# Second pass rebuilt around eight column-block buffers in the scores memory with the affine step done in PSUM, plus finer start-up waits and one more peeled image iteration

A Trainium2 kernel in raw Bass, reviewed for correctness before it was run.

## The reference

~~~python
import numpy as np
import jax
import jax.numpy as jnp
def _softmax(x, axis=-1):
    return jax.nn.softmax(x, axis=axis)
def _gelu(x):
    return jax.nn.gelu(x, approximate=True)
def _silu(x):
    return jax.nn.silu(x)
def _sigmoid(x):
    return jax.nn.sigmoid(x)
def _layernorm(x, axis=-1, eps=1e-5):
    m = jnp.mean(x, axis=axis, keepdims=True)
    v = jnp.var(x, axis=axis, keepdims=True)
    return (x - m) / jnp.sqrt(v + eps)
def _scatter_add(tgt, idx, src, axis=0):
    return tgt.at[idx].add(src)
def _segment_sum(src, seg, n):
    return jax.ops.segment_sum(src, seg, n)
kernel_name = 'mk_conv_seq_d1_conv_nchw256_5c1ebc'
def setup_inputs(seed: int = 0):
    np.random.seed(seed)
    _w = jnp.asarray
    def _rec_inputs():
        import jax
        import jax.numpy as jnp
        _gk = jax.random.key(seed)
        x = -0.0003929 + 0.9999 * jax.random.normal(jax.random.fold_in(_gk, 1), (16, 256, 64, 64), jnp.float32)
        return x
    x = _rec_inputs()
    def _L0_conv_setup():
        import jax, jax.numpy as jnp
        import numpy as np
        BN_EPS = 1e-05
        def conv1x1(x, w, b):
            return jnp.einsum('bchw,oc->bohw', x, w) + b[None, :, None, None]
        def maxpool2(x):
            b, c, h, w = x.shape
            return x.reshape(b, c, h // 2, 2, w // 2, 2).max(axis=(3, 5))
        key = jax.random.key(seed)
        ks = jax.random.split(key, 11)
        C, IC = (256, 128)
        s = 1.0 / np.sqrt(C)
        si = 1.0 / np.sqrt(IC)
        return {'x': jax.random.normal(ks[0], (16, C, 64, 64), dtype=jnp.float32), 'g_w': jax.random.uniform(ks[1], (IC, C), jnp.float32, -s, s), 'g_b': jax.random.uniform(ks[2], (IC,), jnp.float32, -s, s), 'theta_w': jax.random.uniform(ks[3], (IC, C), jnp.float32, -s, s), 'theta_b': jax.random.uniform(ks[4], (IC,), jnp.float32, -s, s), 'phi_w': jax.random.uniform(ks[5], (IC, C), jnp.float32, -s, s), 'phi_b': jax.random.uniform(ks[6], (IC,), jnp.float32, -s, s), 'W_w': jax.random.uniform(ks[7], (C, IC), jnp.float32, -si, si), 'W_b': jax.random.uniform(ks[8], (C,), jnp.float32, -si, si), 'bn_gamma': jax.random.uniform(ks[9], (C,), jnp.float32, 0.5, 1.5), 'bn_beta': jax.random.uniform(ks[10], (C,), jnp.float32, -0.1, 0.1)}
    _L0_conv_all = _L0_conv_setup()
    _L0_conv_in = {k: v for k, v in _L0_conv_all.items() if k in ('g_w', 'g_b', 'theta_w', 'theta_b', 'phi_w', 'phi_b', 'W_w', 'W_b', 'bn_gamma', 'bn_beta', )}
    del _L0_conv_all
    return {
        "x": x,
        "L0_conv_g_w": _L0_conv_in["g_w"],
        "L0_conv_g_b": _L0_conv_in["g_b"],
        "L0_conv_theta_w": _L0_conv_in["theta_w"],
        "L0_conv_theta_b": _L0_conv_in["theta_b"],
        "L0_conv_phi_w": _L0_conv_in["phi_w"],
        "L0_conv_phi_b": _L0_conv_in["phi_b"],
        "L0_conv_W_w": _L0_conv_in["W_w"],
        "L0_conv_W_b": _L0_conv_in["W_b"],
        "L0_conv_bn_gamma": _L0_conv_in["bn_gamma"],
        "L0_conv_bn_beta": _L0_conv_in["bn_beta"],
    }
def reference(x, L0_conv_g_w, L0_conv_g_b, L0_conv_theta_w, L0_conv_theta_b, L0_conv_phi_w, L0_conv_phi_b, L0_conv_W_w, L0_conv_W_b, L0_conv_bn_gamma, L0_conv_bn_beta):
    import jax
    import jax.numpy as jnp
    def _L0_conv_ref(x, g_w, g_b, theta_w, theta_b, phi_w, phi_b, W_w, W_b, bn_gamma, bn_beta):
        import jax, jax.numpy as jnp
        import numpy as np
        BN_EPS = 1e-05
        def conv1x1(x, w, b):
            return jnp.einsum('bchw,oc->bohw', x, w) + b[None, :, None, None]
        def maxpool2(x):
            b, c, h, w = x.shape
            return x.reshape(b, c, h // 2, 2, w // 2, 2).max(axis=(3, 5))
        b, c, h, w = x.shape
        inter = g_w.shape[0]
        g_x = maxpool2(conv1x1(x, g_w, g_b)).reshape(b, inter, -1).transpose(0, 2, 1)
        theta_x = conv1x1(x, theta_w, theta_b).reshape(b, inter, -1).transpose(0, 2, 1)
        phi_x = maxpool2(conv1x1(x, phi_w, phi_b)).reshape(b, inter, -1)
        f = jnp.einsum('bni,bis->bns', theta_x, phi_x)
        f_div_C = jax.nn.softmax(f, axis=1)
        y = jnp.einsum('bns,bsi->bni', f_div_C, g_x)
        y = y.transpose(0, 2, 1).reshape(b, inter, h, w)
        wy = conv1x1(y, W_w, W_b)
        mean = wy.mean(axis=(0, 2, 3))
        var = ((wy - mean[None, :, None, None]) ** 2).mean(axis=(0, 2, 3))
        wy = (wy - mean[None, :, None, None]) * jax.lax.rsqrt(var + BN_EPS)[None, :, None, None]
        wy = wy * bn_gamma[None, :, None, None] + bn_beta[None, :, None, None]
        return wy + x
    def _gn(v, G=32, eps=1e-5):
        B_, C_, H_, W_ = v.shape
        g = v.reshape(B_, G, C_ // G, H_, W_)
        m = jnp.mean(g, axis=(2, 3, 4), keepdims=True)
        s = jnp.var(g, axis=(2, 3, 4), keepdims=True)
        return ((g - m) / jnp.sqrt(s + eps)).reshape(v.shape)
    def _ln_c(v, eps=1e-6):
        m = jnp.mean(v, axis=1, keepdims=True)
        s = jnp.var(v, axis=1, keepdims=True)
        return (v - m) / jnp.sqrt(s + eps)
    def _ln_t(v, eps=1e-5):
        m = jnp.mean(v, axis=-1, keepdims=True)
        s = jnp.var(v, axis=-1, keepdims=True)
        return (v - m) / jnp.sqrt(s + eps)
    def _to_tokens(v):
        B_, C_, H_, W_ = v.shape
        return v.reshape(B_, C_, H_ * W_).transpose(0, 2, 1)
    def _from_tokens(t, like):
        B_, C_, H_, W_ = like.shape
        return t.transpose(0, 2, 1).reshape(B_, C_, H_, W_)
    x = _L0_conv_ref(x, L0_conv_g_w, L0_conv_g_b, L0_conv_theta_w, L0_conv_theta_b, L0_conv_phi_w, L0_conv_phi_b, L0_conv_W_w, L0_conv_W_b, L0_conv_bn_gamma, L0_conv_bn_beta)
    return x
_drawn_inputs = setup_inputs
def setup_inputs(seed=0):
    import zlib
    import numpy as np
    out = dict(_drawn_inputs(seed))
    spreads = {}
    factors = {}
    for name, (base, spread) in spreads.items():
        noise = np.random.default_rng([zlib.crc32(name.encode()), seed]).standard_normal(out[name].shape)
        drawn = base * np.exp(spread * noise) if base else spread * noise
        out[name] = jnp.asarray(drawn.astype(out[name].dtype))
    for name, factor in factors.items():
        out[name] = (out[name] * factor).astype(out[name].dtype)
    return out
~~~

## The kernel before

This version passed the check below.

Parts that the change does not touch are left out, as marked.

~~~python
from contextlib import ExitStack
import concourse.bass as bass
from concourse import mybir
F32 = mybir.dt.float32
F32R = mybir.dt.float32r
ALU = mybir.AluOpType
ACT = mybir.ActivationFunctionType
AX = mybir.AxisListType
P = 128
NB = 512
BN_EPS = 1e-05
POOL_J = (1, 3, 5, 7)
DVE_X = (0, 1)
def nonlocal_block_kernel(nc, x, wT, biases, g_bias_rows, WT, chan, ident_in, out, y_dram):
    B, C, N = x.shape[0], x.shape[1], x.shape[2]
    CH = C // P
    IC = WT.shape[0]
    K = N // NB
    S = N // 4
    J = S // P
    ROW = 64
    HK = K // 2
    HN = HK * NB
    assert IC == P and C == 2 * P and J == K == 8 and N == K * NB
    NPOOL = len(POOL_J)
    NDVE = J - NPOOL
# ... lines 27 to 29 left out
    with ctx:
        def sb(name, shape, dt=F32):
            return ctx.enter_context(nc.sbuf_tensor(name, shape, dt))
        def ps(name, shape):
            return ctx.enter_context(nc.psum_tensor(name, shape, F32))
        def sem(name):
            return ctx.enter_context(nc.semaphore(name))
# ... lines 37 to 73 left out
        bn_img = sb("bn_img", [P, CH, 2])
        bn_all = sb("bn_all", [P, CH, B, 3])
        tokens = sb("tokens", [P, CH, 1])
        bn_tot = sb("bn_tot", [P, CH, 2])
        bn_tmp = sb("bn_tmp", [P, 8, CH])
        bn_scale = sb("bn_scale", [P, CH])
        bn_shift = sb("bn_shift", [P, CH])
        w_stage = scores[:, 0, 0:CH * 3 * P].rearrange("p (c t i) -> p c t i", c=CH, t=3)
        W_stage = scores[:, 0, 1024:1024 + C]
        QT = 2 * NB
        NQ = N // QT
        x2 = [scores[:, q, 0:CH * QT].rearrange("p (c n) -> p c n", c=CH) for q in range(NQ)]
        y2 = [scores[:, q, CH * QT:CH * QT + QT] for q in range(NQ)]
        o2 = [scores[:, NQ + q, 0:CH * QT].rearrange("p (c n) -> p c n", c=CH) for q in range(NQ)]
        f_ps = ps("f_ps", [P, 4, NB])
        ty_ps = ps("ty_ps", [P, 2, NB])
        t_ps = ty_ps[:, 0, :]
        y_ps = ty_ps[:, 1, :]
        wy_ps = ps("wy_ps", [P, CH, NB])
        pairs = [f_ps[:, 0:2, :], f_ps[:, 2:4, :], ty_ps[:, :, :], wy_ps[:, :, :]]
        w_in = sem("w_in")
        w_split_hi = sem("w_split_hi")
        w_split_lo = sem("w_split_lo")
        x_in = [sem(f"x_in{i}") for i in range(3)]
        y_out = sem("y_out")
        xhi_proj = sem("xhi_proj")
        xhi_theta = sem("xhi_theta")
        xlo_proj = sem("xlo_proj")
        xlo_proj_dve = sem("xlo_proj_dve")
        xlo_theta = sem("xlo_theta")
        theta_half_mm = sem("theta_half_mm")
# ... lines 105 to 127 left out
        p_hi_made = sem("p_hi_made")
        p_lo_dve = sem("p_lo_dve")
        p_lo_pool = sem("p_lo_pool")
        y_copied = sem("y_copied")
        y_hi_made = sem("y_hi_made")
        y_lo_made = sem("y_lo_made")
        bn_done = sem("bn_done")
        bn_img_done = sem("bn_img_done")
        sqrt_done = sem("sqrt_done")
        affine_ready = sem("affine_ready")
        x2_in = [sem(f"x2_in{q}") for q in range(NQ)]
        y2_in = [sem(f"y2_in{q}") for q in range(NQ)]
        out_done = [sem(f"out_done{q}") for q in range(NQ)]
        y2_hi_made = sem("y2_hi_made")
        y2_lo_made = sem("y2_lo_made")
        wy2_mm = sem("wy2_mm")
        wy2_scaled = sem("wy2_scaled")
        x_added = sem("x_added")
        def blk(b, k):
            return b * K + k
        def tile(b, k, j):
            return b * (K * J) + (k * J + j)
# ... lines 150 to 154 left out
        def wait_p_lo(eng, v, k, j):
            if j in POOL_J:
                wait(eng, p_lo_pool, blk(v, k) * NPOOL + (POOL_J.index(j) + 1))
            else:
                wait(eng, p_lo_dve, blk(v, k) * NDVE + (j - sum(q < j for q in POOL_J) + 1))
        def slot(j):
            return j % 4
        ORDER = (0, K - 1) + tuple(range(1, K - 1))
        LOADS = K + K - 2
        BUF = [(i + 1) % 3 if i < K else (i - K) % 3 for i in range(LOADS)]
# ... lines 165 to 167 left out
        HALVED = [former_load(i) in DVE_X for i in range(LOADS)]
        def arrivals(u, n):
            return sum(32 if HALVED[q] else 16 for q in range(n) if BUF[q] == u)
        def wait_x_in(eng, b, i):
            u = BUF[i]
            eng.wait_ge(x_in[u], b * arrivals(u, LOADS) + arrivals(u, i + 1))
        def wait_x_lo(eng, b, i):
            if i < K:
# ... lines 176 to 180 left out
        PLACE = (0, 1, "G", 0, 1, "G", 0, 1)
# ... lines 182 to 186 left out
        def wait_proj_x_free(eng, b, k):
            former = [q for q in range(k) if PLACE[q] == PLACE[k]]
            if former:
                wait(eng, g_mm, blk(b, former[-1] + 1))
                if former[-1] == 0:
                    wait(eng, theta_mm, blk(b, 0) + 1)
            elif not (isinstance(b, int) and b < 2):
                wait(eng, y_mm, tile(b - 1, 0, 0) - (2 if PLACE[k] == 0 else 0))
        def exp_tile(k, j):
            return scores[:, j, k * NB:(k + 1) * NB]
        def f32(ap):
            return ap.bitcast(F32)
        block = ctx.enter_context(nc.Block())
        @block.sync
        def _(sp):
            sp.dma_start(w_stage, wT.rearrange("(c p) t i -> p c t i", p=P)).then_inc(w_in, 16)
            sp.dma_start(W_stage, WT).then_inc(w_in, 16)
            sp.dma_start(bias[:, :], biases).then_inc(w_in, 16)
            sp.dma_start(g_bias[:, :], g_bias_rows).then_inc(w_in, 16)
            sp.dma_start(chans[:, :, :], chan.rearrange("(c p) t -> p c t", p=P)).then_inc(w_in, 16)
            sp.dma_start(ident[:, :], ident_in).then_inc(w_in, 16)
            def load(b, i):
                k = i if i < K else ORDER[i - K + 2]
                cols = slice(k * NB, (k + 1) * NB)
                former = former_load(i)
                if HALVED[i]:
                    sp.wait_ge(xlo_proj, blk(b, former) + 1)
                    sp.dma_start(x_raw[:, BUF[i], 0, :], x_v[b, :, 0, cols]).then_inc(x_in[BUF[i]], 16)
                    sp.wait_ge(xlo_proj_dve, b * len(DVE_X) + (DVE_X.index(former) + 1))
                    sp.dma_start(x_raw[:, BUF[i], 1, :], x_v[b, :, 1, cols]).then_inc(x_in[BUF[i]], 16)
                    return
                if former is not None:
                    wait_x_lo(sp, b, former)
                elif not (isinstance(b, int) and b == 0):
                    wait_x_lo(sp, b - 1, max(q for q in range(LOADS) if BUF[q] == BUF[i]))
                sp.dma_start(x_raw[:, BUF[i], :, :], x_v[b, :, :, cols]).then_inc(x_in[BUF[i]], 16)
            for i in range(LOADS):
                load(0, i)
            with sp.Fori(1, B) as b:
                for i in range(LOADS):
                    load(b, i)
            def load2(b, q):
                if isinstance(b, int) and b == 0:
                    if q == 0:
                        wait_p_lo(sp, B - 1, K - 1, J - 1)
                        sp.wait_ge(p_lo_pool, B * K * NPOOL)
                        sp.wait_ge(p_lo_dve, B * K * NDVE)
                        sp.wait_ge(y_out, 16 * (B * K))
                else:
                    sp.wait_ge(x_added, b * (2 * NQ) + (2 * q - 2 * NQ + 2))
                cols = slice(q * QT, (q + 1) * QT)
                sp.dma_start(y2[q], y_dram[b, :, cols]).then_inc(y2_in[q], 16)
                sp.dma_start(x2[q], x_v[b, :, :, cols]).then_inc(x2_in[q], 16)
            for q in range(NQ):
                load2(0, q)
            with sp.Fori(1, B) as b:
                for q in range(NQ):
                    load2(b, q)
            for q in range(NQ):
                sp.wait_ge(out_done[q], 16 * B)
        @block.tensor
        def _(pe):
            def split_product(acc, parts, start, stop):
                last = None
                n = len(parts)
                for i, (a_hi, a_lo, m_hi, m_lo) in enumerate(parts):
                    nc.tensor.matmul(acc, a_lo, m_hi, start=start and i == 0, stop=False)
                    nc.tensor.matmul(acc, a_hi, m_lo, start=False, stop=False)
                    last = nc.tensor.matmul(acc, a_hi, m_hi, start=False, stop=stop and i == n - 1)
                return last
            def weights(t, x_hi, x_lo):
                return [(w_hi[:, c, t, :], w_lo[:, c, t, :], x_hi[:, c, :], x_lo[:, c, :]) for c in range(CH)]
            def project(b, k):
                wait_x_lo(pe, b, k)
                bank = 2 * (k % 2)
                if k < 2:
                    wait(pe, f_stored, tile(b, 0, 0) - (2 - 2 * k) if not isinstance(b, int) or b else 0)
                else:
                    wait(pe, phi_pooled, blk(b, k - 1))
                    wait(pe, g_pooled, blk(b, k - 1))
                x_hi, x_lo = proj_x(k)
                split_product(f_ps[:, bank, :], weights(1, x_hi, x_lo), True, True).then_inc(phi_mm, 1)
                split_product(f_ps[:, bank + 1, :], weights(2, x_hi, x_lo), True, True).then_inc(g_mm, 1)
            def transpose_g(b, k):
                wait(pe, g_pooled, blk(b, k) + 1)
                if k:
                    wait(pe, gT_copied, blk(b, k))
                elif not (isinstance(b, int) and b < 2):
                    wait(pe, y_copied, blk(b - 1, 0))
                nc.tensor.matmul(y_ps[:, 0:P], g_raw[:, k % 2, :], ident[:, :], start=True, stop=True,
                                 is_transpose=True).then_inc(gT_mm, 1)
            def theta_early(b, k):
                wait(pe, th_lo_made, blk(b, k))
                x_hi, x_lo = proj_x(ORDER[k])
                split_product(t_ps, weights(0, x_hi, x_lo), True, True).then_inc(theta_mm, 1)
            def theta_half(b, k, c):
                wait(pe, xlo_theta, b * (2 * (K - 2)) + (2 * (k - 2) + c + 1))
                if c == 0:
                    wait(pe, th_lo_made, blk(b, k))
                split_product(t_ps, [(w_hi[:, c, 0, :], w_lo[:, c, 0, :], xm_hi[:, :], xm_lo[:, :])],
                              c == 0, c == CH - 1).then_inc(theta_mm if c == CH - 1 else theta_half_mm, 1)
            def score(b, k, j):
                if j == 0:
                    wait(pe, th_lo_made, blk(b, k) + 1)
                if k == 0:
                    wait(pe, phi_lo_made, blk(b, j) + 1)
                    if j in (0, 2):
                        wait(pe, g_pooled, blk(b, K - 1 + j // 2))
                if k or j >= 4:
                    wait(pe, f_stored, tile(b, k, j) - 3)
                cols = slice(j * P, (j + 1) * P)
                split_product(f_ps[:, j % 4, :], [(phi_hi[:, cols], phi_lo[:, cols], th_hi[:, :], th_lo[:, :])],
                              True, True).then_inc(f_mm, 1)
            def attend(v, k, j):
                if k % HK == 0:
                    wait(pe, gn_lo_made, v * (2 * J) + (k // HK * J + j + 1))
                if j == 0:
                    wait(pe, y_copied, blk(v, k))
                    if k == 0 and not (isinstance(v, int) and v == B - 1):
                        wait(pe, gT_copied, blk(v + 2, 0))
                wait_p_lo(pe, v, k, j)
                s = slot(j)
                split_product(y_ps[:, :], [(gn_hi[:, j, :], gn_lo[:, j, :], ring_hi[:, s, :], ring_lo[:, s, :])],
                              j == 0, j == J - 1).then_inc(y_mm, 1)
            def output_conv(v, k):
                wait(pe, y_lo_made, blk(v, k) + 1)
                wait(pe, bn_done, blk(v, k))
                for c in range(CH):
                    cols = slice(c * P, (c + 1) * P)
                    last = split_product(wy_ps[:, c, :], [(W_hi[:, cols], W_lo[:, cols], y_hi[:, :], y_lo[:, :])],
                                         True, True)
                last.then_inc(wy_mm, 1)
            def projections(b, v=None):
                for k in range(K):
                    project(b, k)
# ... lines 322 to 327 left out
                transpose_g(b, K - 1)
            def main(b=None, v=None):
                for k in range(K):
                    for s in range(J + 2):
# ... lines 332 to 336 left out
                            if k == 0 and s == 3:
                                attend(v, k, 0)
                                attend(v, k, 1)
                            elif s >= (4 if k == 0 else 2):
                                attend(v, k, s - 2)
                        if b is not None and s == J and 1 <= k < K - 1:
                            theta_half(b, k + 1, 1)
                    if v is not None and k:
                        output_conv(v, k - 1)
            pe.wait_ge(w_split_lo, 2)
            projections(0)
            main(0)
            projections(1)
            with pe.Fori(1, B - 1) as b:
                main(b, b - 1)
                projections(b + 1, b - 1)
            main(B - 1, B - 2)
            output_conv(B - 2, K - 1)
            main(None, B - 1)
            output_conv(B - 1, K - 1)
            def output_conv2(b, q):
                pe.wait_ge(y2_lo_made, b * NQ + (q + 1))
                for c in range(CH):
                    m = 2 * q + c
                    if not (isinstance(b, int) and b == 0 and m < 4):
                        pe.wait_ge(wy2_scaled, b * (2 * NQ) + (m - 3))
                    for h in range(2):
                        cols = slice(c * P, (c + 1) * P)
                        s = 2 * (q % 2) + h
                        last = split_product(pairs[m % 4][:, h, :],
                                             [(W_hi[:, cols], W_lo[:, cols], ring_hi[:, s, :], ring_lo[:, s, :])],
                                             True, True)
                    last.then_inc(wy2_mm, 1)
            pe.wait_ge(bn_done, B * K)
            pe.wait_ge(f_stored, tile(B, 0, 0))
            pe.wait_ge(y_copied, B * K)
            pe.wait_ge(th_lo_made, B * K)
            for q in range(NQ):
                output_conv2(0, q)
            with pe.Fori(1, B) as b:
                for q in range(NQ):
                    output_conv2(b, q)
        @block.scalar
        def _(act):
            def exp_half(b, h, j):
                if j == 0:
                    wait(act, max_made, 2 * b + (h + 1))
                    wait(act, factor_made, b)
                cols = scores[:, j, h * HN:(h + 1) * HN]
                nc.scalar.activation(cols, cols, ACT.Exp, bias=neg_max[:, h, j:j + 1],
                                     accum_out=half_sum[:, h, j:j + 1]).then_inc(exp_done, 1)
            def exp_hi(v, k, j):
# ... lines 389 to 398 left out
                else:
                    wait(act, y_mm, tile(v, k, j) - 3)
                nc.scalar.activation(ring_hi[:, slot(j), :], exp_tile(k, j), ACT.Identity).then_inc(p_hi_made, 1)
            def theta_x_hi(b, k, c):
                i = K + k - 2
# ... lines 404 to 406 left out
                else:
                    wait(act, theta_half_mm, b * (K - 2) + (k - 1))
                nc.scalar.activation(xm_hi[:, :], x_raw[:, BUF[i], c, :], ACT.Identity).then_inc(xhi_theta, 1)
            def theta_hi(b, k):
                wait(act, theta_mm, blk(b, k) + 1)
                wait(act, f_mm, tile(b, k, 0))
                nc.scalar.activation(th_hi[:, :], t_ps, ACT.Identity, bias=bias[:, 0:1]).then_inc(th_hi_made, 1)
            def copy_y(v, k):
                wait(act, y_mm, tile(v, k, J))
                wait(act, y_out, v * (16 * K) + 16 * k)
                wait(act, y_lo_made, blk(v, k))
                nc.scalar.copy(y32[:, :], y_ps).then_inc(y_copied, 1)
                act.wait_ge(y_copied, blk(v, k) + 1)
                wait(act, wy_mm, blk(v, k))
                nc.scalar.activation(y_hi[:, :], y32[:, :], ACT.Identity).then_inc(y_hi_made, 1)
                act.dma_start(y_dram[v, :, ORDER[k] * NB:(ORDER[k] + 1) * NB], y32[:, :]).then_inc(y_out, 16)
            def scaled_g_hi(v, h, j):
                if j == 0:
                    wait(act, factor_made, v + 1)
                    if h == 0 and not (isinstance(v, int) and v == B - 1):
                        wait(act, g_mm, blk(v + 1, 2 + max(q for q in range(K) if PLACE[q] == "G")) - 1)
                wait(act, y_mm, tile(v, HK - 1, j) + 1 if h else tile(v - 1, K - 1, j) + 1
                     if not (isinstance(v, int) and v == 0) else 0)
                nc.scalar.activation(gn_hi[:, j, :], gT[:, par(v), j, :], ACT.Identity,
                                     scale=factor[:, h, j:j + 1]).then_inc(gn_hi_made, 1)
            def split_weights():
                act.wait_ge(w_in, 16 * 6)
                nc.scalar.activation(w_hi[:, :, :, :], w_stage, ACT.Identity).then_inc(w_split_hi, 1)
                nc.scalar.activation(W_hi[:, :], W_stage, ACT.Identity).then_inc(w_split_hi, 1)
            def softmax_corrections(e):
                wait(act, shift_made, 2 * e + 2)
                nc.scalar.activation(corr[:, :, :], shift_h[:, :, :], ACT.Exp).then_inc(corr_made, 1)
            def projections(b, e=None):
                if e is not None:
                    softmax_corrections(e)
                    exp_half(e, 1, 0)
                    exp_half(e, 1, 1)
                for k in range(K):
                    wait(act, phi_pooled, blk(b, k) + 1)
                    nc.scalar.activation(phi_hi[:, k * P:(k + 1) * P], phi_raw[:, k % 2, :], ACT.Identity,
                                         bias=bias[:, 1:2]).then_inc(phi_hi_made, 1)
                    if k == 0:
                        theta_hi(b, 0)
# ... lines 450 to 453 left out
            def start_attending(v):
                for j in range(4):
                    exp_hi(v, 0, j)
                for j in range(J):
                    scaled_g_hi(v, 0, j)
            def main(b=None, v=None):
                for k in range(K):
                    for j in range(J):
# ... lines 462 to 475 left out
                        if k == HK - 1:
                            scaled_g_hi(v, 1, J - 1)
                        copy_y(v, k)
                    if b is not None and k < K - 2:
                        theta_x_hi(b, k + 2, 0)
            split_weights()
            projections(0)
            main(0)
            projections(1, 0)
            with act.Fori(1, B - 1) as b:
                main(b, b - 1)
                projections(b + 1, b)
            main(B - 1, B - 2)
            softmax_corrections(B - 1)
            for j in range(J):
                exp_half(B - 1, 1, j)
            start_attending(B - 1)
            main(None, B - 1)
            act.wait_ge(bn_img_done, 2 * B + 1)
            nc.scalar.activation(bn_tmp[:, 1, :], bn_tmp[:, 0, :], ACT.Sqrt).then_inc(sqrt_done, 1)
            def y2_hi(b, q):
                act.wait_ge(y2_in[q], b * 16 + 16)
                if not (isinstance(b, int) and b == 0 and q < 2):
                    act.wait_ge(wy2_mm, b * (2 * NQ) + (2 * q - 2))
                s = 2 * (q % 2)
                nc.scalar.activation(ring_hi[:, s:s + 2, :], y2[q].rearrange("p (h n) -> p h n", h=2),
                                     ACT.Identity).then_inc(y2_hi_made, 1)
            def scale_shift(b, q):
                for c in range(CH):
                    m = 2 * q + c
                    act.wait_ge(wy2_mm, b * (2 * NQ) + (m + 1))
                    if c == 0 and not (isinstance(b, int) and b == 0):
                        act.wait_ge(out_done[q], b * 16)
                    nc.scalar.activation(o2[q][:, c, :].rearrange("p (h n) -> p h n", h=2), pairs[m % 4],
                                         ACT.Identity, bias=bn_shift[:, c:c + 1],
                                         scale=bn_scale[:, c:c + 1]).then_inc(wy2_scaled, 1)
            def store(b, q):
                act.wait_ge(x_added, b * (2 * NQ) + (2 * q + 2))
                act.dma_start(out_v[b, :, :, q * QT:(q + 1) * QT], o2[q]).then_inc(out_done[q], 16)
            def second(b, first=False, last=False):
                for q in range(NQ):
                    if q < NQ - 1:
                        y2_hi(b, q + 1)
                    elif not last:
                        y2_hi(b + 1, 0)
                    scale_shift(b, q)
                    if q:
                        store(b, q - 1)
                    elif not first:
                        store(b - 1, NQ - 1)
            y2_hi(0, 0)
            act.wait_ge(affine_ready, 1)
            second(0, first=True)
            with act.Fori(1, B - 1) as b:
                second(b)
            second(B - 1, last=True)
            store(B - 1, NQ - 1)
        @block.vector
        def _(dve):
            def low_of_weights():
                dve.wait_ge(w_split_hi, 2)
                nc.vector.tensor_tensor(w_lo[:, :, :, :], w_stage, f32(w_hi[:, :, :, :]),
                                        ALU.subtract).then_inc(w_split_lo, 1)
                nc.vector.tensor_tensor(W_lo[:, :], W_stage, f32(W_hi[:, :]), ALU.subtract).then_inc(w_split_lo, 1)
                nc.vector.memset(tokens[:, :, :], float(N)).then_inc(w_split_lo, 1)
                dve.wait_ge(w_split_lo, 3)
            def proj_x_hi(b, k):
                wait_x_in(dve, b, k)
                wait_proj_x_free(dve, b, k)
                hi, lo = proj_x(k)
                nc.vector.tensor_copy(hi, x_raw[:, BUF[k], :, :]).then_inc(xhi_proj, 1)
                if k in DVE_X:
                    wait(dve, xhi_proj, blk(b, k) + 1)
                    nc.vector.tensor_tensor(lo[:, 1, :], x_raw[:, BUF[k], 1, :], f32(hi[:, 1, :]),
                                            ALU.subtract).then_inc(xlo_proj_dve, 1)
            def pool_phi_g(b, k):
                bank = 2 * (k % 2)
# ... lines 553 to 565 left out
            def phi_low(b, k):
# ... lines 567 to 569 left out
                nc.vector.scalar_tensor_tensor(phi_lo[:, cols], phi_raw[:, k % 2, :], bias[:, 1:2],
                                               f32(phi_hi[:, cols]), ALU.add, ALU.subtract).then_inc(phi_lo_made, 1)
            def copy_gT(b, k):
                wait(dve, gT_mm, blk(b, k) + 1)
                nc.vector.tensor_tensor(gT[:, par(b), k, :], y_ps[:, 0:P], g_bias[:, :],
                                        ALU.add).then_inc(gT_copied, 1)
            def theta_lo(b, k):
                wait(dve, th_hi_made, blk(b, k) + 1)
                nc.vector.scalar_tensor_tensor(th_lo[:, :], t_ps, bias[:, 0:1], f32(th_hi[:, :]),
                                               ALU.add, ALU.subtract).then_inc(th_lo_made, 1)
            def store_f(b, k, j, v):
                wait(dve, f_mm, tile(b, k, j) + 1)
# ... lines 582 to 587 left out
            def exp_lo(v, k, j):
# ... lines 589 to 591 left out
                nc.vector.tensor_tensor(ring_lo[:, slot(j), :], exp_tile(k, j), f32(ring_hi[:, slot(j), :]),
                                        ALU.subtract).then_inc(p_lo_dve, 1)
            def half_max(b, h):
                wait(dve, f_stored, tile(b, (h + 1) * HK, 0))
                wait(dve, exp_done, b * (2 * J))
                wait(dve, shift_made, b * 2)
                nc.vector.tensor_reduce(neg_max[:, h, :], block_max[:, :, h * HK:(h + 1) * HK], AX.X, ALU.max,
                                        negate=True).then_inc(max_made, 1)
            def max_shift(b):
                wait(dve, max_made, 2 * b + 2)
# ... lines 602 to 605 left out
                for h in range(2):
                    last = nc.vector.tensor_tensor(shift_h[:, h, :], neg_all[:, :], neg_max[:, h, :], ALU.subtract)
                last.then_inc(shift_made, 1)
            def softmax_factors(b):
                wait(dve, exp_done, (b + 1) * (2 * J))
# ... lines 611 to 614 left out
                wait(dve, chain, 3 * b + 1)
                nc.vector.tensor_tensor(total[:, :], part_sum[:, 0, :], part_sum[:, 1, :], ALU.add).then_inc(chain, 1)
                wait(dve, chain, 3 * b + 2)
                nc.vector.reciprocal(inv_total[:, :], total[:, :]).then_inc(chain, 1)
                wait(dve, chain, 3 * b + 3)
                for h in range(2):
                    last = nc.vector.tensor_tensor(factor[:, h, :], corr[:, h, :], inv_total[:, :], ALU.mult)
                last.then_inc(factor_made, 1)
            def scaled_g_lo(v, h, j):
                if j == 0:
                    wait(dve, factor_made, v + 1)
                wait(dve, gn_hi_made, v * (2 * J) + (h * J + j + 1))
                nc.vector.scalar_tensor_tensor(gn_lo[:, j, :], gT[:, par(v), j, :], factor[:, h, j:j + 1],
                                               f32(gn_hi[:, j, :]), ALU.mult, ALU.subtract).then_inc(gn_lo_made, 1)
            def y_low(v, k):
                wait(dve, y_hi_made, blk(v, k) + 1)
                nc.vector.tensor_tensor(y_lo[:, :], y32[:, :], f32(y_hi[:, :]),
                                        ALU.subtract).then_inc(y_lo_made, 1)
            def block_stats(v, k):
                wait(dve, wy_mm, blk(v, k) + 1)
                if k == 0:
                    wait(dve, bn_img_done, 2 * v)
                for c in range(CH):
                    last = nc.vector.bn_stats(bn_blk[:, c, k, :], wy_ps[:, c, :])
                last.then_inc(bn_done, 1)
            def image_stats(v):
                wait(dve, bn_done, blk(v, K))
                nc.vector.tensor_scalar(bn_all[:, :, bass.ds(v, 1), 0], tokens[:, :, :], 1.0, None, ALU.mult)
                for c in range(CH):
                    last = nc.vector.bn_aggr(bn_img[:, c, :], bn_blk[:, c, :, :])
                last.then_inc(bn_img_done, 1)
                wait(dve, bn_img_done, 2 * v + 1)
                nc.vector.tensor_copy(bn_all[:, :, bass.ds(v, 1), 1], bn_img[:, :, 0:1])
                nc.vector.tensor_scalar(bn_all[:, :, bass.ds(v, 1), 2], bn_img[:, :, 1:2], float(N), None,
                                        ALU.mult).then_inc(bn_img_done, 1)
            def projections(b, e=None, v=None):
                proj_x_hi(b, 0)
                if e is not None:
# ... lines 653 to 679 left out
            def start_attending(v):
                exp_lo(v, 0, 0)
                softmax_factors(v)
            def main(b=None, v=None):
                for k in range(K):
                    for j in range(J):
# ... lines 686 to 702 left out
                    if v is not None and k == HK - 1:
                        scaled_g_lo(v, 1, J - 2)
                        scaled_g_lo(v, 1, J - 1)
                    if b is not None and k == HK - 1:
                        half_max(b, 0)
            low_of_weights()
            projections(0)
            main(0)
            projections(1, 0)
            with dve.Fori(1, B - 1) as b:
                main(b, b - 1)
                projections(b + 1, b, b - 1)
            main(B - 1, B - 2)
            half_max(B - 1, 1)
            max_shift(B - 1)
            y_low(B - 2, K - 1)
            block_stats(B - 2, K - 2)
            block_stats(B - 2, K - 1)
            image_stats(B - 2)
# ... lines 722 to 735 left out
            var_eps, root, guess, mean_all, tmp, tmp2 = (bn_tmp[:, i, :] for i in range(6))
            nc.vector.tensor_scalar(var_eps, bn_tot[:, :, 1], BN_EPS, None, ALU.add).then_inc(bn_img_done, 1)
            dve.wait_ge(sqrt_done, 1)
            link(nc.vector.reciprocal(guess, root))
            link(nc.vector.tensor_tensor(tmp, guess, guess, ALU.mult))
            link(nc.vector.tensor_tensor(tmp2, tmp, var_eps, ALU.mult))
            link(nc.vector.tensor_scalar(tmp, tmp2, -0.5, 1.5, ALU.mult, ALU.add))
            link(nc.vector.tensor_tensor(tmp2, guess, tmp, ALU.mult))
            link(nc.vector.tensor_tensor(bn_scale[:, :], tmp2, chans[:, :, 1], ALU.mult))
            link(nc.vector.tensor_tensor(mean_all, bn_tot[:, :, 0], chans[:, :, 0], ALU.add))
            link(nc.vector.tensor_tensor(tmp, chans[:, :, 0], mean_all, ALU.subtract))
            link(nc.vector.tensor_tensor(tmp2, tmp, bn_scale[:, :], ALU.mult))
            nc.vector.tensor_tensor(bn_shift[:, :], tmp2, chans[:, :, 2], ALU.add).then_inc(affine_ready, 1)
            def y2_lo(b, q):
                dve.wait_ge(y2_hi_made, b * NQ + (q + 1))
                s = 2 * (q % 2)
                nc.vector.tensor_tensor(ring_lo[:, s:s + 2, :], y2[q].rearrange("p (h n) -> p h n", h=2),
                                        f32(ring_hi[:, s:s + 2, :]), ALU.subtract).then_inc(y2_lo_made, 1)
            def add_x(b, q):
                dve.wait_ge(x2_in[q], b * 16 + 16)
                for c in range(CH):
                    dve.wait_ge(wy2_scaled, b * (2 * NQ) + (2 * q + c + 1))
                    nc.vector.tensor_tensor(o2[q][:, c, :], o2[q][:, c, :], x2[q][:, c, :],
                                            ALU.add).then_inc(x_added, 1)
            def second(b, last):
                for q in range(NQ):
                    if q < NQ - 1:
                        y2_lo(b, q + 1)
                    elif not last:
                        y2_lo(b + 1, 0)
                    add_x(b, q)
            y2_lo(0, 0)
            second(0, False)
            with dve.Fori(1, B - 1) as b:
                second(b, False)
            second(B - 1, True)
        @block.gpsimd
        def _(pool):
            def proj_x_lo(b, k):
                hi, lo = proj_x(k)
                wait(pool, xhi_proj, blk(b, k) + 1)
                for c in range(1 if k in DVE_X else CH):
                    last = nc.gpsimd.tensor_tensor(lo[:, c, :], x_raw[:, BUF[k], c, :], f32(hi[:, c, :]), ALU.subtract)
                last.then_inc(xlo_proj, 1)
            def theta_x_lo(b, k, c):
                wait(pool, xhi_theta, b * (2 * (K - 2)) + (2 * (k - 2) + c + 1))
                nc.gpsimd.tensor_tensor(xm_lo[:, :], x_raw[:, BUF[K + k - 2], c, :], f32(xm_hi[:, :]),
                                        ALU.subtract).then_inc(xlo_theta, 1)
            def projections(b):
                for k in range(K):
                    proj_x_lo(b, k)
            def main(b=None, v=None):
                for k in range(K):
                    for n, j in enumerate(POOL_J):
                        if v is not None:
                            wait(pool, p_hi_made, tile(v, k, j) + 1)
                            nc.gpsimd.tensor_tensor(ring_lo[:, slot(j), :], exp_tile(k, j),
                                                    f32(ring_hi[:, slot(j), :]),
                                                    ALU.subtract).then_inc(p_lo_pool, 1)
                        if b is not None and 1 <= k < K - 1:
                            if n == 0:
                                theta_x_lo(b, k + 1, 0)
                            if n == 2:
                                theta_x_lo(b, k + 1, 1)
            projections(0)
            main(0)
            projections(1)
            with pool.Fori(1, B - 1) as b:
                main(b, b - 1)
                projections(b + 1)
            main(B - 1, B - 2)
            main(None, B - 1)
def kernel(**inputs):
    import numpy as np
    import concourse.bacc as bacc
    from concourse import mybir as mb
    from concourse.bass_utils import run_bass_kernel_spmd as run
    def arr(name):
        return np.asarray(inputs[name])
    x = np.ascontiguousarray(arr("x"))
    B, C, H, W = x.shape
# ... lines 817 to 826 left out
    IC = arrays["WT_dram"].shape[0]
    nc = bacc.Bacc("TRN2", target_bir_lowering=False, num_devices=1)
    args = [nc.dram_tensor(n, a.shape, mb.dt.from_np(a.dtype), kind="ExternalInput").ap() for n, a in arrays.items()]
    out = nc.dram_tensor("out_dram", (B, C, H * W), mb.dt.float32, kind="ExternalOutput").ap()
    y = nc.dram_tensor("y_dram", (B, IC, H * W), mb.dt.float32).ap()
# ... lines 832 to 835 left out
~~~

## The change

The second pass (output convolution, batch-norm affine, residual add) now uses eight buffers, each laid over one column block of `scores`. Its first loads can therefore start while the last image is still being attended. The affine result stays in PSUM and the residual add writes into the x buffer, which is then stored, so no separate output buffer is needed. At start-up, the first x loads go ahead of `W_stage`, `chans` and the later x blocks, with their own semaphores. Image 1 is peeled out of the dynamic loops on the four compute queues.

~~~diff
--- before.py
+++ after.py
@@ -81,18 +81,23 @@
         w_stage = scores[:, 0, 0:CH * 3 * P].rearrange("p (c t i) -> p c t i", c=CH, t=3)
         W_stage = scores[:, 0, 1024:1024 + C]
         QT = 2 * NB
         NQ = N // QT
-        x2 = [scores[:, q, 0:CH * QT].rearrange("p (c n) -> p c n", c=CH) for q in range(NQ)]
-        y2 = [scores[:, q, CH * QT:CH * QT + QT] for q in range(NQ)]
-        o2 = [scores[:, NQ + q, 0:CH * QT].rearrange("p (c n) -> p c n", c=CH) for q in range(NQ)]
+        NBUF = K
+        IMGS = NBUF // NQ
+        ROUNDS = B // IMGS
+        assert B % IMGS == 0 and CH * 2 + 2 <= J
+        x2 = [[scores[:, 2 * c:2 * c + 2, n * NB:(n + 1) * NB] for c in range(CH)] for n in range(NBUF)]
+        y2 = [scores[:, 2 * CH:2 * CH + 2, n * NB:(n + 1) * NB] for n in range(NBUF)]
         f_ps = ps("f_ps", [P, 4, NB])
         ty_ps = ps("ty_ps", [P, 2, NB])
         t_ps = ty_ps[:, 0, :]
         y_ps = ty_ps[:, 1, :]
         wy_ps = ps("wy_ps", [P, CH, NB])
         pairs = [f_ps[:, 0:2, :], f_ps[:, 2:4, :], ty_ps[:, :, :], wy_ps[:, :, :]]
         w_in = sem("w_in")
+        ident_arrived = sem("ident_arrived")
+        W_arrived = sem("W_arrived")
         w_split_hi = sem("w_split_hi")
         w_split_lo = sem("w_split_lo")
         x_in = [sem(f"x_in{i}") for i in range(3)]
         y_out = sem("y_out")
@@ -134,11 +139,11 @@
         bn_done = sem("bn_done")
         bn_img_done = sem("bn_img_done")
         sqrt_done = sem("sqrt_done")
         affine_ready = sem("affine_ready")
-        x2_in = [sem(f"x2_in{q}") for q in range(NQ)]
-        y2_in = [sem(f"y2_in{q}") for q in range(NQ)]
-        out_done = [sem(f"out_done{q}") for q in range(NQ)]
+        x2_in = [sem(f"x2_in{n}") for n in range(NBUF)]
+        y2_in = [sem(f"y2_in{n}") for n in range(NBUF)]
+        out_done = [sem(f"out_done{n}") for n in range(NBUF)]
         y2_hi_made = sem("y2_hi_made")
         y2_lo_made = sem("y2_lo_made")
         wy2_mm = sem("wy2_mm")
         wy2_scaled = sem("wy2_scaled")
@@ -199,13 +204,10 @@
         block = ctx.enter_context(nc.Block())
         @block.sync
         def _(sp):
             sp.dma_start(w_stage, wT.rearrange("(c p) t i -> p c t i", p=P)).then_inc(w_in, 16)
-            sp.dma_start(W_stage, WT).then_inc(w_in, 16)
             sp.dma_start(bias[:, :], biases).then_inc(w_in, 16)
             sp.dma_start(g_bias[:, :], g_bias_rows).then_inc(w_in, 16)
-            sp.dma_start(chans[:, :, :], chan.rearrange("(c p) t -> p c t", p=P)).then_inc(w_in, 16)
-            sp.dma_start(ident[:, :], ident_in).then_inc(w_in, 16)
             def load(b, i):
                 k = i if i < K else ORDER[i - K + 2]
                 cols = slice(k * NB, (k + 1) * NB)
                 former = former_load(i)
@@ -219,32 +221,39 @@
                     wait_x_lo(sp, b, former)
                 elif not (isinstance(b, int) and b == 0):
                     wait_x_lo(sp, b - 1, max(q for q in range(LOADS) if BUF[q] == BUF[i]))
                 sp.dma_start(x_raw[:, BUF[i], :, :], x_v[b, :, :, cols]).then_inc(x_in[BUF[i]], 16)
-            for i in range(LOADS):
+            load(0, 0)
+            sp.dma_start(ident[:, :], ident_in).then_inc(ident_arrived, 16)
+            load(0, 1)
+            sp.dma_start(W_stage, WT).then_inc(W_arrived, 16)
+            sp.dma_start(chans[:, :, :], chan.rearrange("(c p) t -> p c t", p=P)).then_inc(W_arrived, 16)
+            for i in range(2, LOADS):
                 load(0, i)
             with sp.Fori(1, B) as b:
                 for i in range(LOADS):
                     load(b, i)
-            def load2(b, q):
-                if isinstance(b, int) and b == 0:
-                    if q == 0:
-                        wait_p_lo(sp, B - 1, K - 1, J - 1)
-                        sp.wait_ge(p_lo_pool, B * K * NPOOL)
-                        sp.wait_ge(p_lo_dve, B * K * NDVE)
-                        sp.wait_ge(y_out, 16 * (B * K))
+            def load2(t, n):
+                if isinstance(t, int) and t == 0:
+                    sp.wait_ge(p_lo_pool, (blk(B - 1, n) + 1) * NPOOL)
+                    sp.wait_ge(p_lo_dve, (blk(B - 1, n) + 1) * NDVE)
                 else:
-                    sp.wait_ge(x_added, b * (2 * NQ) + (2 * q - 2 * NQ + 2))
+                    sp.wait_ge(out_done[n], t * (16 * CH))
+                b = t * IMGS + n // NQ
+                q = n % NQ
                 cols = slice(q * QT, (q + 1) * QT)
-                sp.dma_start(y2[q], y_dram[b, :, cols]).then_inc(y2_in[q], 16)
-                sp.dma_start(x2[q], x_v[b, :, :, cols]).then_inc(x2_in[q], 16)
-            for q in range(NQ):
-                load2(0, q)
-            with sp.Fori(1, B) as b:
-                for q in range(NQ):
-                    load2(b, q)
-            for q in range(NQ):
-                sp.wait_ge(out_done[q], 16 * B)
+                sp.dma_start(y2[n], y_dram[b, :, cols].rearrange("p (h n) -> p h n", h=2)).then_inc(y2_in[n], 16)
+                for c in range(CH):
+                    sp.dma_start(x2[n][c], x_v[b, :, c, cols].rearrange("p (h n) -> p h n", h=2)).then_inc(x2_in[n], 16)
+            sp.wait_ge(y_out, 16 * (IMGS * K))
+            for n in range(NBUF):
+                load2(0, n)
+            sp.wait_ge(y_out, 16 * (B * K))
+            with sp.Fori(1, ROUNDS) as t:
+                for n in range(NBUF):
+                    load2(t, n)
+            for n in range(NBUF):
+                sp.wait_ge(out_done[n], ROUNDS * (16 * CH))
         @block.tensor
         def _(pe):
             def split_product(acc, parts, start, stop):
                 last = None
@@ -342,41 +351,44 @@
                         if b is not None and s == J and 1 <= k < K - 1:
                             theta_half(b, k + 1, 1)
                     if v is not None and k:
                         output_conv(v, k - 1)
-            pe.wait_ge(w_split_lo, 2)
+            pe.wait_ge(w_split_lo, 1)
+            pe.wait_ge(ident_arrived, 16)
             projections(0)
             main(0)
             projections(1)
-            with pe.Fori(1, B - 1) as b:
+            main(1, 0)
+            projections(2, 0)
+            with pe.Fori(2, B - 1) as b:
                 main(b, b - 1)
                 projections(b + 1, b - 1)
             main(B - 1, B - 2)
             output_conv(B - 2, K - 1)
             main(None, B - 1)
             output_conv(B - 1, K - 1)
-            def output_conv2(b, q):
-                pe.wait_ge(y2_lo_made, b * NQ + (q + 1))
+            def output_conv2(t, n):
+                pe.wait_ge(y2_lo_made, t * NBUF + (n + 1))
                 for c in range(CH):
-                    m = 2 * q + c
-                    if not (isinstance(b, int) and b == 0 and m < 4):
-                        pe.wait_ge(wy2_scaled, b * (2 * NQ) + (m - 3))
+                    m = CH * n + c
+                    if not (isinstance(t, int) and t == 0 and m < 4):
+                        pe.wait_ge(x_added, t * (CH * NBUF) + (m - 3))
                     for h in range(2):
                         cols = slice(c * P, (c + 1) * P)
-                        s = 2 * (q % 2) + h
+                        s = 2 * (n % 2) + h
                         last = split_product(pairs[m % 4][:, h, :],
                                              [(W_hi[:, cols], W_lo[:, cols], ring_hi[:, s, :], ring_lo[:, s, :])],
                                              True, True)
                     last.then_inc(wy2_mm, 1)
             pe.wait_ge(bn_done, B * K)
             pe.wait_ge(f_stored, tile(B, 0, 0))
             pe.wait_ge(y_copied, B * K)
             pe.wait_ge(th_lo_made, B * K)
-            for q in range(NQ):
-                output_conv2(0, q)
-            with pe.Fori(1, B) as b:
-                for q in range(NQ):
-                    output_conv2(b, q)
+            for n in range(NBUF):
+                output_conv2(0, n)
+            with pe.Fori(1, ROUNDS) as t:
+                for n in range(NBUF):
+                    output_conv2(t, n)
         @block.scalar
         def _(act):
             def exp_half(b, h, j):
                 if j == 0:
@@ -429,10 +441,11 @@
                      if not (isinstance(v, int) and v == 0) else 0)
                 nc.scalar.activation(gn_hi[:, j, :], gT[:, par(v), j, :], ACT.Identity,
                                      scale=factor[:, h, j:j + 1]).then_inc(gn_hi_made, 1)
             def split_weights():
-                act.wait_ge(w_in, 16 * 6)
+                act.wait_ge(w_in, 16 * 3)
                 nc.scalar.activation(w_hi[:, :, :, :], w_stage, ACT.Identity).then_inc(w_split_hi, 1)
+                act.wait_ge(W_arrived, 16 * 2)
                 nc.scalar.activation(W_hi[:, :], W_stage, ACT.Identity).then_inc(w_split_hi, 1)
             def softmax_corrections(e):
                 wait(act, shift_made, 2 * e + 2)
                 nc.scalar.activation(corr[:, :, :], shift_h[:, :, :], ACT.Exp).then_inc(corr_made, 1)
@@ -481,9 +494,11 @@
             split_weights()
             projections(0)
             main(0)
             projections(1, 0)
-            with act.Fori(1, B - 1) as b:
+            main(1, 0)
+            projections(2, 1)
+            with act.Fori(2, B - 1) as b:
                 main(b, b - 1)
                 projections(b + 1, b)
             main(B - 1, B - 2)
             softmax_corrections(B - 1)
@@ -492,51 +507,52 @@
             start_attending(B - 1)
             main(None, B - 1)
             act.wait_ge(bn_img_done, 2 * B + 1)
             nc.scalar.activation(bn_tmp[:, 1, :], bn_tmp[:, 0, :], ACT.Sqrt).then_inc(sqrt_done, 1)
-            def y2_hi(b, q):
-                act.wait_ge(y2_in[q], b * 16 + 16)
-                if not (isinstance(b, int) and b == 0 and q < 2):
-                    act.wait_ge(wy2_mm, b * (2 * NQ) + (2 * q - 2))
-                s = 2 * (q % 2)
-                nc.scalar.activation(ring_hi[:, s:s + 2, :], y2[q].rearrange("p (h n) -> p h n", h=2),
-                                     ACT.Identity).then_inc(y2_hi_made, 1)
-            def scale_shift(b, q):
+            def y2_hi(t, n):
+                act.wait_ge(y2_in[n], t * 16 + 16)
+                if not (isinstance(t, int) and t == 0 and n < 2):
+                    act.wait_ge(wy2_mm, t * (CH * NBUF) + CH * (n - 1))
+                s = 2 * (n % 2)
+                nc.scalar.activation(ring_hi[:, s:s + 2, :], y2[n], ACT.Identity).then_inc(y2_hi_made, 1)
+            def scale_shift(t, n):
                 for c in range(CH):
-                    m = 2 * q + c
-                    act.wait_ge(wy2_mm, b * (2 * NQ) + (m + 1))
-                    if c == 0 and not (isinstance(b, int) and b == 0):
-                        act.wait_ge(out_done[q], b * 16)
-                    nc.scalar.activation(o2[q][:, c, :].rearrange("p (h n) -> p h n", h=2), pairs[m % 4],
-                                         ACT.Identity, bias=bn_shift[:, c:c + 1],
+                    m = CH * n + c
+                    act.wait_ge(wy2_mm, t * (CH * NBUF) + (m + 1))
+                    nc.scalar.activation(pairs[m % 4], pairs[m % 4], ACT.Identity, bias=bn_shift[:, c:c + 1],
                                          scale=bn_scale[:, c:c + 1]).then_inc(wy2_scaled, 1)
-            def store(b, q):
-                act.wait_ge(x_added, b * (2 * NQ) + (2 * q + 2))
-                act.dma_start(out_v[b, :, :, q * QT:(q + 1) * QT], o2[q]).then_inc(out_done[q], 16)
-            def second(b, first=False, last=False):
-                for q in range(NQ):
-                    if q < NQ - 1:
-                        y2_hi(b, q + 1)
+            def store(t, n):
+                b = t * IMGS + n // NQ
+                q = n % NQ
+                act.wait_ge(x_added, t * (CH * NBUF) + (CH * n + CH))
+                for c in range(CH):
+                    act.dma_start(out_v[b, :, c, q * QT:(q + 1) * QT].rearrange("p (h n) -> p h n", h=2),
+                                  x2[n][c]).then_inc(out_done[n], 16)
+            def second(t, first=False, last=False):
+                for n in range(NBUF):
+                    if n < NBUF - 1:
+                        y2_hi(t, n + 1)
                     elif not last:
-                        y2_hi(b + 1, 0)
-                    scale_shift(b, q)
-                    if q:
-                        store(b, q - 1)
+                        y2_hi(t + 1, 0)
+                    scale_shift(t, n)
+                    if n:
+                        store(t, n - 1)
                     elif not first:
-                        store(b - 1, NQ - 1)
+                        store(t - 1, NBUF - 1)
             y2_hi(0, 0)
             act.wait_ge(affine_ready, 1)
             second(0, first=True)
-            with act.Fori(1, B - 1) as b:
-                second(b)
-            second(B - 1, last=True)
-            store(B - 1, NQ - 1)
+            with act.Fori(1, ROUNDS - 1) as t:
+                second(t)
+            second(ROUNDS - 1, last=True)
+            store(ROUNDS - 1, NBUF - 1)
         @block.vector
         def _(dve):
             def low_of_weights():
-                dve.wait_ge(w_split_hi, 2)
+                dve.wait_ge(w_split_hi, 1)
                 nc.vector.tensor_tensor(w_lo[:, :, :, :], w_stage, f32(w_hi[:, :, :, :]),
                                         ALU.subtract).then_inc(w_split_lo, 1)
+                dve.wait_ge(w_split_hi, 2)
                 nc.vector.tensor_tensor(W_lo[:, :], W_stage, f32(W_hi[:, :]), ALU.subtract).then_inc(w_split_lo, 1)
                 nc.vector.memset(tokens[:, :, :], float(N)).then_inc(w_split_lo, 1)
                 dve.wait_ge(w_split_lo, 3)
             def proj_x_hi(b, k):
@@ -708,9 +724,11 @@
             low_of_weights()
             projections(0)
             main(0)
             projections(1, 0)
-            with dve.Fori(1, B - 1) as b:
+            main(1, 0)
+            projections(2, 1, 0)
+            with dve.Fori(2, B - 1) as b:
                 main(b, b - 1)
                 projections(b + 1, b, b - 1)
             main(B - 1, B - 2)
             half_max(B - 1, 1)
@@ -745,31 +763,31 @@
             link(nc.vector.tensor_tensor(mean_all, bn_tot[:, :, 0], chans[:, :, 0], ALU.add))
             link(nc.vector.tensor_tensor(tmp, chans[:, :, 0], mean_all, ALU.subtract))
             link(nc.vector.tensor_tensor(tmp2, tmp, bn_scale[:, :], ALU.mult))
             nc.vector.tensor_tensor(bn_shift[:, :], tmp2, chans[:, :, 2], ALU.add).then_inc(affine_ready, 1)
-            def y2_lo(b, q):
-                dve.wait_ge(y2_hi_made, b * NQ + (q + 1))
-                s = 2 * (q % 2)
-                nc.vector.tensor_tensor(ring_lo[:, s:s + 2, :], y2[q].rearrange("p (h n) -> p h n", h=2),
-                                        f32(ring_hi[:, s:s + 2, :]), ALU.subtract).then_inc(y2_lo_made, 1)
-            def add_x(b, q):
-                dve.wait_ge(x2_in[q], b * 16 + 16)
+            def y2_lo(t, n):
+                dve.wait_ge(y2_hi_made, t * NBUF + (n + 1))
+                s = 2 * (n % 2)
+                nc.vector.tensor_tensor(ring_lo[:, s:s + 2, :], y2[n], f32(ring_hi[:, s:s + 2, :]),
+                                        ALU.subtract).then_inc(y2_lo_made, 1)
+            def add_x(t, n):
+                dve.wait_ge(x2_in[n], t * (16 * CH) + 16 * CH)
                 for c in range(CH):
-                    dve.wait_ge(wy2_scaled, b * (2 * NQ) + (2 * q + c + 1))
-                    nc.vector.tensor_tensor(o2[q][:, c, :], o2[q][:, c, :], x2[q][:, c, :],
-                                            ALU.add).then_inc(x_added, 1)
-            def second(b, last):
-                for q in range(NQ):
-                    if q < NQ - 1:
-                        y2_lo(b, q + 1)
+                    m = CH * n + c
+                    dve.wait_ge(wy2_scaled, t * (CH * NBUF) + (m + 1))
+                    nc.vector.tensor_tensor(x2[n][c], pairs[m % 4], x2[n][c], ALU.add).then_inc(x_added, 1)
+            def second(t, last=False):
+                for n in range(NBUF):
+                    if n < NBUF - 1:
+                        y2_lo(t, n + 1)
                     elif not last:
-                        y2_lo(b + 1, 0)
-                    add_x(b, q)
+                        y2_lo(t + 1, 0)
+                    add_x(t, n)
             y2_lo(0, 0)
-            second(0, False)
-            with dve.Fori(1, B - 1) as b:
-                second(b, False)
-            second(B - 1, True)
+            second(0)
+            with dve.Fori(1, ROUNDS - 1) as t:
+                second(t)
+            second(ROUNDS - 1, last=True)
         @block.gpsimd
         def _(pool):
             def proj_x_lo(b, k):
                 hi, lo = proj_x(k)
@@ -799,9 +817,11 @@
                                 theta_x_lo(b, k + 1, 1)
             projections(0)
             main(0)
             projections(1)
-            with pool.Fori(1, B - 1) as b:
+            main(1, 0)
+            projections(2)
+            with pool.Fori(2, B - 1) as b:
                 main(b, b - 1)
                 projections(b + 1)
             main(B - 1, B - 2)
             main(None, B - 1)
~~~

## The check

The check is the build for the chip, then a run in the instruction-level simulator with its race detector on. The run must end, and the outputs must be finite and agree with the reference within bounds. The ways it can end:

A. it passes
B. a data race: two accesses to the same memory (SBUF, PSUM or DRAM) that nothing orders, a PSUM bank conflict among them
C. a semaphore race: a wait that different increments can meet, or an increment or clear that is not ordered with a wait and can change what the wait sees
D. deadlock or hang: instructions wait on each other for ever, whether the build finds the cycle, the simulator stops, or the run times out
E. NaN or inf turns up in an output or on the way
F. wrong values: finite, but they differ from the reference by more than the check allows
G. a read of memory that was never written or still holds another tile's data, or an access out of bounds
H. the build refuses the kernel: no space, an operand or instruction that the hardware rules do not allow, or a check of the builder such as low-precision accumulation
I. the chip stops the program with an error

## The review, before the run

Sizes: B=16, K=J=8, CH=2, NQ=4, so NBUF=8, IMGS=2, ROUNDS=8.

**Early loads into `scores`.** `x2[n]` and `y2[n]` cover rows 0:4 and 4:6 of column block n, which is `exp_tile(n, j)` of the last image.
- `load2(0, n)` waits `p_lo_pool` at (121+n)*4 and `p_lo_dve` at (121+n)*4. For n=7 that is 512 on each, the exact totals.
- Pool's j=7 step waits `p_hi_made`, so ScalarE's eight reads of the block are also behind it.
- `exp_half(B - 1, 1, j)` precedes `start_attending` on ScalarE, so no exponential write remains.
- Blocks still being read have other columns. A race detector using bounding ranges would object, but the old `out_v` stores already interleaved in flight.

**`y_dram`.** Round 0 reads images 0 and 1. `sp.wait_ge(y_out, 16 * (IMGS * K))` is 256, which is 16 blocks. `copy_y` waits for the previous store, so increments are serial and 256 means exactly those blocks. The full 2048 is awaited before round 1.

**Buffer reuse.** `load2(t, n)` waits `out_done[n]` at 32t, both stores of every earlier round. The store follows `x_added`, `wy2_scaled`, `wy2_mm`, `y2_lo_made` and `y2_hi_made`, so old readers of `y2[n]` are covered too. `x2_in[n]` is awaited at 32t+32. The Trainium skill's DMA page warns about in-flight DMAs sharing a semaphore; here every wait asks for the full sum, and the next increment depends on it.

**PSUM.** Four pairs fill eight banks.
- PE writes conv m after `x_added` reaches 16t+m-3, exactly the add of m-4. For t=1, m=0 that is 13, the add of m=12.
- ScalarE rewrites the pair after `wy2_mm` 16t+m+1, and VectorE reads after `wy2_scaled` 16t+m+1. No two engines share a bank unordered.
- First use keeps the waits on `bn_done`, `f_stored`, `y_copied` and `th_lo_made`.
- The add has one PSUM input, within the limit in the skill's PSUM page. ScalarE's in-place write is fp32, and the next conv starts with `start=True`.

**Ring slots.** `y2_hi(t, n)` waits `wy2_mm` at 16t+2(n-1), so conv n-2 is done. The first two fills follow `copy_y(B-1, 7)`, which waited for every `y_mm`.

**Deadlock.** `scale_shift(n)` needs conv 2n+1, which needs adds through n-2; VectorE reaches those without needing scale n. `store(n-1)` needs add n-1, whose scale is already issued. `y2_hi(t, 7)` needs `store(t-1, 7)`, issued at n=0 of that round. No cycle.

**Start-up.** `w_in` has three DMAs and waits 48; `W_arrived` has two and waits 32; `ident` is awaited by PE. PE now waits only `w_split_lo` 1, but `output_conv` waits `y_lo_made`, which VectorE raises after its own `dve.wait_ge(w_split_lo, 3)`. So `W_hi`, `W_lo` and `chans` are ordered transitively. `store_f` overwrites `W_stage` only after the same wait.

**Peel.** PE (1,0)/(2,0), ScalarE (1,0)/(2,1), VectorE (1,0)/(2,1,0) and Pool (1,0)/(2) equal the old first trip. Image 2 is not below 2, so the `b < 2` skips do not fire for it. Integer v=0 now reaches helpers that used to see a loop value. The visible tests for None use `is not None`; a truth test on v in an omitted line would be the danger.

**Shapes and indices.** Loads, stores and adds are all [128, 2, 512]. Image t*2+n//4 and quarter n%4 cover all 16 images; `store(t - 1, 7)` stays in range. The new form is a rearrange after a dynamic index, which only splits a contiguous dimension.

**Numerics.** Same fp32 operations in the same order. Semaphores grow by 14.

Least trust: the early `load2(0, n)` into `scores`, then integer v=0 in the omitted lines.

Chances: A 83%, B 6%, C 2%, D 2%, E 0.5%, F 2%, G 1%, H 3%, I 0.5%.

Forecast: A.

## The result

The version passed the check.

## Why

The version passed. The text shows no earlier failing try and no run with a part left out, so each reason below rests on the lines and each slip is reasoned (not run).

**Loads into live `scores`.** Buffer n lies over column block n of rows 0 to 5. The last image can still be reading the later blocks when round 0 starts loading.
- SP waits for `(blk(B - 1, n) + 1) * NPOOL` on `p_lo_pool`, and for the same product with `NDVE` on `p_lo_dve`. With B=16 and K=8 that is (121+n)*4, which covers every low-part read of block n.
- Pool's step for j=7 follows `wait(pool, p_hi_made, tile(v, k, j) + 1)`, so the eight ScalarE reads of the block are covered too.
- Without the `+ 1`, the load of block n could land while block n was still being split, which is a data race.

**`y_dram` read before all of it is written.** Round 0 needs only images 0 and 1. The wait is `16 * (IMGS * K)` = 256. `copy_y` waits for `y_out` at `v * (16 * K) + 16 * k` before it issues the next store. At most one store is in flight, so 256 can only mean the first sixteen blocks. Round 1 comes after the full 2048.

**PSUM pairs.** ScalarE now writes the scaled result back into the pair, and VectorE reads it there. The last reader has therefore moved from ScalarE to VectorE. PE's wait moved with it, to `pe.wait_ge(x_added, t * (CH * NBUF) + (m - 3))`, which is the add of product m-4. Had it stayed on `wy2_scaled`, that wait alone would not have covered VectorE's read of the pair.

**Buffer reuse.** A reload waits for `out_done[n]` at `t * (16 * CH)`, which is both stores of each earlier round. Those stores follow `x_added`, which follows the product and both splits of `y2[n]`. The wait on `x2_in[n]` is for 32t+32, the sum of both loads. Waiting for only 16 more would have let the first add run on a half that had not landed.

**Ring.** `y2_hi` waits for `wy2_mm` at 16t+2(n-1), so the product that last used the two slots is finished.

**Start-up order.** VectorE does not reach `proj_x_hi(0, 0)` until `low_of_weights` has seen `w_split_hi` at 2, which needs `W_arrived`. `W_stage` and `chans` are issued after `load(0, 1)`.
- The three x buffers make load 3 the first that must wait for a former load, on `xlo_proj`.
- Nothing ahead of `W_stage` in SP's queue waits for compute. Had `W_stage` come after `load(0, 3)`, SP would have waited for Pool, Pool for VectorE, VectorE for ScalarE, and ScalarE for the `W_stage` load still behind SP's wait.
- PE's wait fell to `w_split_lo` 1, but `output_conv` waits for `y_lo_made`. VectorE raises that after `dve.wait_ge(w_split_lo, 3)`.
- `ident` got its own wait on PE.

**Peel.** On PE, ScalarE, VectorE and Pool the peeled calls have the arguments of the old first trip, and the loops now start at 2.

**Not settled.** The pass does not show how much time the change saves, nor how it behaves with another B. The bodies of `former_load`, `wait_x_lo`, `wait` and parts of `main` are left out, so their part is inferred from the pass.

## On a chip

The pass does not show that a chip raises no collision: the Trainium skill's page "PSUM — Partial Sum Buffer" says that two engines on one bank and quadrant at once raise an error and can corrupt data. In the second pass PE's wait on `x_added`, ScalarE's on `wy2_mm` and VectorE's on `wy2_scaled` order the three engines on each pair, but no chip run is shown.

## The review in hindsight

The forecast was right. The deciding step was to redo the waits for the new last readers. It matched PE's `x_added` wait to the add of product m-4, `out_done[n]` to both stores, and the early loads to exact counts on `p_lo_pool` and `p_lo_dve`.

It also closed the lowered PE wait through `y_lo_made` and `dve.wait_ge(w_split_lo, 3)`, which is easy to miss.

Two steps were thin. The start-up paragraph counted `w_in` and `W_arrived` but did not check where SP issues the `W_stage` load against the first x load that waits for compute. That position is what keeps the start from a cycle. The remark that "the old `out_v` stores already interleaved in flight" concerns DRAM, so it says little about how interleaved column blocks in SBUF would be judged. Neither changed the outcome.

## What to carry to other kernels

When a stage between a producer and its consumer starts to work in place, find the new last reader of each buffer and check that the overwriter waits for that reader, on its semaphore or on one that follows it. When loads are moved earlier, count the wait that frees each block down to the last read of that block. When DMAs are reordered on one queue, check that no DMA needed by compute sits behind a wait on that same compute.
